# A change to a kernel

A Trainium2 kernel in raw Bass. Each change is traced through the code before it is run; then its result is given, and at the end why.

## The inputs

From the reference program:

~~~python
kernel_name = 'mk_gnn_resnorm_d4_gnn_r8_02e40a'
~~~

The reference program's inputs, by name, type and shape:

~~~text
x: float32 [6250, 160]
src: int32 [206250]
dst: int32 [206250]
edge_attr_16: float32 [206250, 16]
edge_attr_3: float32 [206250, 3]
edge_attr_4: float32 [206250, 4]
edge_attr_64: float32 [206250, 64]
node_vec1: float32 [6250, 1]
L0_gnn_W_skip0: float32 [64, 96]
L0_gnn_W_skip1: float32 [32, 32]
L0_gnn_W_nl0: float32 [64, 64]
L0_gnn_W_nl1: float32 [32, 32]
L0_gnn_W_fc1: float32 [64, 64]
L0_gnn_W_fc2: float32 [64, 224]
L0_gnn_W_out_s: float32 [96, 96]
L0_gnn_W_out_v: float32 [128, 32]
L1_gnn_gamma_s: float32 [64]
L1_gnn_beta_s: float32 [64]
L1_gnn_gamma_v: float32 [32]
L1_gnn_Ws_src: float32 [64, 64]
L1_gnn_Wv_src: float32 [32, 32]
L1_gnn_Ws_dst: float32 [64, 64]
L1_gnn_Wv_dst: float32 [32, 32]
L1_gnn_W_rbf: float32 [16, 224]
L1_gnn_W_alpha: float32 [96, 64]
L1_gnn_alpha_dot: float32 [1, 4, 16]
L1_gnn_Ws_val: float32 [96, 64]
L1_gnn_Wv_val: float32 [128, 32]
L1_gnn_Wg: float32 [64, 32]
L1_gnn_w2_ss: float32 [64]
L1_gnn_w2_sv: float32 [64]
L1_gnn_w2_vs: float32 [32]
L1_gnn_w2_vv0: float32 [32]
L1_gnn_w2_vv1: float32 [32]
L1_gnn_Ws_vlin: float32 [96, 64]
L1_gnn_Wv_vlin: float32 [128, 32]
L1_gnn_Wps: float32 [64, 64]
L1_gnn_Wpv: float32 [32, 32]
L2_gnn_wm000: float32 [64, 1, 64]
L2_gnn_wm011: float32 [64, 1, 32]
L2_gnn_wm101: float32 [32, 1, 32]
L2_gnn_wm110: float32 [32, 1, 64]
L2_gnn_lm0: float32 [64, 64]
L2_gnn_lm1: float32 [32, 32]
L2_gnn_wu000: float32 [64, 64, 64]
L2_gnn_wu011: float32 [64, 32, 32]
L2_gnn_wu101: float32 [32, 64, 32]
L2_gnn_wu110: float32 [32, 32, 64]
L2_gnn_lu0: float32 [64, 64]
L2_gnn_lu1: float32 [32, 32]
L3_gnn_Wm_ss: float32 [64, 64]
L3_gnn_Wm_vv: float32 [32, 64]
L3_gnn_Wm_sv: float32 [64, 32]
L3_gnn_Wm_vs: float32 [32, 32]
L3_gnn_Lm_s: float32 [64, 64]
L3_gnn_Lm_v: float32 [32, 32]
L3_gnn_Wu_ss: float32 [64, 64, 64]
L3_gnn_Wu_vv: float32 [32, 32, 64]
L3_gnn_Wu_sv: float32 [64, 32, 32]
L3_gnn_Wu_vs: float32 [32, 64, 32]
L3_gnn_Lu_s: float32 [64, 64]
L3_gnn_Lu_v: float32 [32, 32]
~~~

## The kernel

This version passes the check below. Parts that the changes do not touch are left out, as marked.

~~~python
from contextlib import ExitStack
import concourse.bass as bass
from concourse import mybir
F32 = mybir.dt.float32
I32 = mybir.dt.int32
BF16 = mybir.dt.bfloat16
ALU = mybir.AluOpType
ACT = mybir.ActivationFunctionType
AX = mybir.AxisListType
P = 128
N, E = 6250, 206250
NB = 2 * -(-N // (2 * P))
# ... lines 13 to 19 left out
D = CS + 3 * CV
ACC_ROWS = NP + P
ADD_TABLES = 2
SM_TABLES = 6
# ... lines 24 to 37 left out
SMW = 4 + 4 * HD
# ... lines 39 to 43 left out
class Tile:
    def __init__(self, i, j, unroll, number, off=0, held=None):
        self.i, self.j, self.unroll, self.number, self.off, self.held = i, j, unroll, number, off, held
# ... lines 47 to 59 left out
    def count(self, more=0, each=1):
        return self.value(each * self.unroll, each * (self.unroll * self.off + self.j) + more)
    def dma(self, before=0):
        return self.value(16, 16 * (self.off + 1 - before))
    def reuses(self, slots):
        return not self.first_turns() or self.unroll * (self.i + self.off) + self.j >= slots
def run_steps(eng, step, lag, unroll, number, held=(), peel=1):
    turns = number // unroll
    assert turns * unroll == number and lag <= unroll
    for i in range(peel):
        for j in range(unroll):
            step(Tile(i, j, unroll, number))
    with eng.Fori(peel, turns) as i:
        registers = {(a, c): eng.snap(eng.to_reg(i * a + c)) for a, c in held} or None
        for j in range(unroll):
            step(Tile(i, j, unroll, number, 0, registers))
    for j in range(lag):
        step(Tile(turns, j, unroll, number))
def edge_steps(eng, step, lag, held=()):
# ... lines 79 to 81 left out
def bcast(ap, shape):
    return ap.to_broadcast(list(shape))
class Phase:
# ... lines 85 to 102 left out
    def sem(self, name):
        s = self.ctx.enter_context(self.nc.semaphore(f"{self.name}_{name}"))
        self.sems.append(s)
        return s
    def sems_of(self, name, n):
        return [self.sem(f"{name}{k}") for k in range(n)]
def prepare(nc, g, A, own):
    with Phase(nc, "prep") as ph:
# ... lines 111 to 115 left out
        loaded, made, unit, stored, consts, rooted = (ph.sem(n) for n in ("loaded", "cast", "unit", "stored", "consts", "rooted"))
        towards = own[:, :, META:META + 3]
        with nc.Block() as block:
# ... lines 119 to 136 left out
            def _(dve):
# ... lines 138 to 144 left out
                dve.tensor_reduce(norm[:, :], square[:, :, :], AX.X, ALU.add).then_inc(unit, 1)
# ... lines 146 to 158 left out
def order_edges(nc, g, A, own, pay_rows, x, table):
    with Phase(nc, "order") as ph:
# ... lines 161 to 175 left out
        gran_i, gran_f, after = ph.sb("gran_i", [P, NG], I32), ph.sb("gran_f", [P, NG]), ph.sb("after", [P, NG])
# ... lines 177 to 184 left out
        wl, hid_ps, hid_set, w_ps, own_set = (ph.sem(n) for n in ("weights", "hid_ps", "hid_set", "w_ps", "own_set"))
        feat_in = ph.sems_of("feat_in", RING)
        earlier, work = scan, part[0]
        keys = [ph.sb(f"keys{k}", [P, 2 * P]) for k in range(RING // 2)]
        hit = [ph.sb(f"hit{k}", [P, 2 * P]) for k in range(2)]
        keys_in, hits, marked = ph.sems_of("keys_in", RING // 2), ph.sem("hits"), ph.sem("marked")
        WN = ph.sb("WN", [P, 2, D])
        row, rowT = ([ph.sb(f"{n}{k}", [P, 2 * P]) for k in range(2)] for n in ("row", "rowT"))
        mapped = [ph.sb(f"mapped{k}", [P, D]) for k in range(2)]
        nl, rows_blank, turned, turned_sb, map_ps, map_set = (ph.sem(n) for n in ("nl", "rows_blank", "turned", "turned_sb", "map_ps", "map_set"))
        row_in, stored = ph.sems_of("row_in", 2), ph.sems_of("stored", 2)
        consts, chained, counted, summed, afters, block_ps, tmp_set, ranked, stage_set, filled = (ph.sem(n) for n in (
# ... lines 197 to 200 left out
        with nc.Block() as block:
            @block.sync
            def _(sp):
# ... lines 204 to 206 left out
                def node(s):
                    if s.exists():
                        if s.reuses(2):
                            sp.wait_ge(turned, s.count(-1))
                        sp.dma_start(row[s.j][:, 0:D], x[bass.ds(s.t() * P, P), :]).then_inc(row_in[s.j], 16)
# ... lines 212 to 216 left out
                for k in range(2):
                    sp.wait_ge(stored[k], 16 * (NB // 2))
# ... lines 219 to 228 left out
            def _(pool):
# ... lines 230 to 236 left out
                for b in range(BLOCKS):
# ... lines 238 to 240 left out
                    pool.tensor_tensor(rank[:, :], rank[:, :], part[b % 2][:, :], ALU.add).then_inc(ranked, 1)
# ... lines 242 to 259 left out
            def _(pe):
                pe.wait_ge(nl, 16)
                pe.wait_ge(rows_blank, 1)
                def node(b):
                    pe.wait_ge(row_in[b.j], b.dma())
# ... lines 265 to 267 left out
                    pe.transpose(ps_h[b.j][:, P:2 * P], row[b.j][:, P:2 * P], g.ident[:, :]).then_inc(turned, 1)
# ... lines 269 to 275 left out
                pe.wait_ge(map_set, NB)
# ... lines 277 to 284 left out
                def step(s):
                    if s.exists():
                        t = s
                        pe.wait_ge(feat_in[t.j], t.dma())
# ... lines 289 to 300 left out
            def _(act):
                def node(b):
# ... lines 303 to 307 left out
                    if b.reuses(2):
                        act.wait_ge(stored[b.j], b.dma(1))
# ... lines 310 to 328 left out
            def _(dve):
# ... lines 330 to 336 left out
                dve.memset(row[1][:, D:2 * P], 0.0).then_inc(rows_blank, 1)
# ... lines 338 to 416 left out
                dve.tensor_tensor(g.put_i[:, :], work[:, :], g.key_f[:, :], ALU.add).then_inc(marked, 1)
                dve.wait_ge(marked, 3)
def edge_layer0(nc, g, table, pay_rows, meta_rows, acc):
# ... lines 420 to 422 left out
    with Phase(nc, "e0") as ph:
# ... lines 424 to 433 left out
        row_in, = g.pool_dmas["e0"]
        pay_in, meta_out = ph.sems_of("pay_in", RING), ph.sems_of("meta_out", RING)
        (consts, cleared, take_set, ext_set, same_set, scalars_set, along_set, sides_set, dots_set, cross_set, feats, sv_set, sums_ps,
         added) = (ph.sem(n) for n in (
# ... lines 438 to 445 left out
        with nc.Block() as block:
            @block.sync
            def _(sp):
                rows_of, meta_of = pay_rows.rearrange("(p t) w -> p t w", p=P), meta_rows.rearrange("(p t) w -> p t w", p=P)
                def step(s):
                    if s.exists():
                        if s.reuses(RING):
                            sp.wait_ge(meta_out[s.j], s.dma(1))
# ... lines 454 to 456 left out
                    if t.exists():
                        sp.wait_ge(pay_in[t.j], t.dma())
# ... lines 459 to 463 left out
            def _(pool):
                pool.iota(iota_i[:, :], pattern=[[1, P]], base=0, channel_multiplier=0).then_inc(consts, 1)
                def step(t):
# ... lines 467 to 473 left out
                    for q in range(QUAD):
                        pool.indirect_dma_start(out=rows[t.j][:, q, 0:D], out_offset=None, in_=table,
                                                in_offset=bass.IndirectOffsetOnAxis(ap=take[t.j][:, q:q + 1], axis=0)).then_inc(row_in[t.j], 16)
# ... lines 477 to 494 left out
            def _(act):
                def step(s):
# ... lines 497 to 500 left out
                    act.wait_ge(row_in[t.j], landed(t))
# ... lines 502 to 512 left out
            def _(dve):
# ... lines 514 to 517 left out
                def indices(t):
                    if t.reuses(RING):
                        dve.wait_ge(row_in[t.j], t.value(16 * QUAD, 16 * QUAD * t.off))
                    dve.wait_ge(pay_in[t.j], t.dma())
                    dve.tensor_copy(take[t.j][:, :].unsqueeze(2), pay[t.j][:, :, TO:TO + 1].bitcast(I32)).then_inc(take_set, 1)
                def products(t):
                    b, r, f, w = t.j % 2, rows[t.j], feat[t.j % 2], pay[t.j]
                    dve.wait_ge(row_in[t.j], landed(t))
# ... lines 526 to 530 left out
                    dve.tensor_tensor(same[b][:, :, :], bcast(iota[:, :].unsqueeze(1), (P, QUAD, P)),
                                      bcast(w[:, :, LO:LO + 1], (P, QUAD, P)), ALU.is_equal).then_inc(same_set, 1)
# ... lines 533 to 546 left out
                    dve.tensor_reduce(dots[:, :, :], along[:, :, :].rearrange("p q (c m) -> p q m c", c=3), AX.X, ALU.add).then_inc(dots_set, 1)
# ... lines 548 to 552 left out
                    dve.tensor_tensor(parts(f[:, :, CR:CR + 3 * CV], 3), parts(left[:, :, :], 3),
                                      bcast(w[:, :, 2 * CS + 2 * CV:WNUM].unsqueeze(2), (P, QUAD, 3, CV)), ALU.mult).then_inc(feats, 1)
                def step(s):
# ... lines 556 to 562 left out
                    if t.exists():
                        for k in range(PER):
# ... lines 565 to 569 left out
                            dve.tensor_tensor(at, at, sums[t.j % 2][k][:, 0:AGG0], ALU.add).then_inc(added, 1)
                run_steps(dve, step, 4, RING, STEPS, peel=2)
class Linked:
    def __init__(self, eng, sem, each):
        self.eng, self.sem, self.each, self.k = eng, sem, each, 0
    def start(self, item):
        self.item, self.k = item, 0
    def link(self, ins):
        self.k += 1
        ins.then_inc(self.sem, 1)
        self.eng.wait_ge(self.sem, self.item.count(self.k, self.each))
    def end(self):
        assert self.k == self.each, self.k
def layernorm(dve, chain, y, stats, out, squares, roots, item, nth, each):
# ... lines 584 to 586 left out
    dve.tensor_scalar(stats[:, 8:9], stats[:, 7:8], EPS, None, ALU.add).then_inc(squares, 1)
    dve.wait_ge(roots, item.count(nth, each))
    chain.link(dve.reciprocal(stats[:, 8:9], stats[:, 8:9]))
    return dve.tensor_scalar(out, y, stats[:, 6:7], stats[:, 8:9], ALU.subtract, ALU.mult)
def root(act, at, squares, roots, item, nth, each):
    act.wait_ge(squares, item.count(nth, each))
    act.activation(at, at, ACT.Sqrt).then_inc(roots, 1)
def load_matrix(eng, dst, src, sem):
    eng.dma_start(dst[:, :, :], src.rearrange("(k p) n -> p k n", p=P)).then_inc(sem, 16)
def nodes_after_0(nc, g, A, x, acc, x_out, src_table, combs):
    with Phase(nc, "n1") as ph:
# ... lines 598 to 600 left out
        row = [ph.sb(f"row{k}", [P, 2 * P]) for k in two]
# ... lines 602 to 616 left out
        (wl, scaled, blank, agg_set, agg_t, aggT_set, rowT_set, o_set, sig_set, chained, new_set, nrm_set,
         nrm_t, nrmT_set, c_set, out_set, upd_set, squares, roots) = (ph.sem(n) for n in names)
        row_in, stored = ph.sems_of("row_in", 2), ph.sems_of("stored", 2)
        PUTS = 2 + SM_TABLES
        with nc.Block() as block:
            @block.sync
            def _(sp):
# ... lines 624 to 628 left out
                def store(p):
                    where = bass.ds(p.t() * P, P)
                    sp.wait_ge(new_set, p.count(1))
# ... lines 632 to 636 left out
                def step(b):
                    where = bass.ds(b.t() * P, P)
                    if b.reuses(2):
                        sp.wait_ge(upd_set, b.count(-1))
                    sp.dma_start(row[b.j][:, 0:D], x[where, :]).then_inc(row_in[b.j], 16)
# ... lines 642 to 646 left out
                for k in two:
                    sp.wait_ge(stored[k], 16 * PUTS * (NB // 2))
            @block.tensor
            def _(pe):
                pe.wait_ge(scaled, 1)
                pe.wait_ge(blank, 1)
                def step(b):
                    pe.wait_ge(agg_set, b.count(1))
                    pe.wait_ge(row_in[b.j], b.dma())
# ... lines 656 to 663 left out
                    if b.reuses(2):
                        pe.wait_ge(upd_set, b.count(0))
# ... lines 666 to 684 left out
            def _(act):
# ... lines 686 to 691 left out
                def step(b):
# ... lines 693 to 698 left out
                    if b.reuses(2):
                        act.wait_ge(upd_set, b.count(-1))
# ... lines 701 to 722 left out
            def _(dve):
# ... lines 724 to 731 left out
                def step(b):
# ... lines 733 to 740 left out
                    dve.tensor_tensor(yb[:, :], yb[:, :], row[b.j][:, 0:D], ALU.add).then_inc(upd_set, 1)
                    dve.wait_ge(upd_set, b.count(1))
                    if b.reuses(2):
                        dve.wait_ge(stored[b.j], b.value(16 * PUTS, 16 * PUTS * b.off))
                    layernorm(dve, chain, yb[:, :], s, new[b.j][:, :], squares, roots, b, 1, 2).then_inc(new_set, 1)
                    dve.wait_ge(new_set, b.count(1))
# ... lines 747 to 753 left out
                    dve.tensor_scalar(s[:, 19:20], s[:, 17:18], 1.0 / CV, EPS, ALU.mult, ALU.add).then_inc(squares, 1)
                    dve.wait_ge(roots, b.count(2, 2))
# ... lines 756 to 761 left out
                    dve.tensor_tensor(nv[:, 0:CS], nv[:, 0:CS], bet[:, :], ALU.add).then_inc(nrm_set, 1)
                    chain.end()
                node_steps(dve, step)
def edge_layer1(nc, g, A, src_table, combs):
    SLOTS = SM_TABLES
    COUNTS = [(SLOTS, c) for c in range(-SLOTS, SLOTS + 1)] + [(16, 16 * c) for c in (-1, 0, 1)]
    with Phase(nc, "e1") as ph:
# ... lines 769 to 791 left out
        ps_m1, ps_m2, ps_a, ps_h, ps_x, ps_g = (ph.ps(n) for n in ("ps_m1", "ps_m2", "ps_a", "ps_h", "ps_x", "ps_g"))
        wl, made, wready, blank = (ph.sem(n) for n in ("weights", "made", "wready", "blank"))
        keys_in, rbf_in, yt_in = ph.sems_of("keys_in", SLOTS), ph.sems_of("rbf_in", SLOTS), ph.sems_of("yt_in", SLOTS)
        srow_in, crow_in, written = g.pool_dmas["e1"]
        (take_set, put_set, w_ps, mv_set, prods, sv1_set, by_y1_set, pairs_set, feats1, m1_t, m1T_set, a_ps, th_set, ra_set, sg_set,
         vv_set, lr_set, sv2_set, by_y2_set, feats2, m2_t, m2T_set, h_ps, masks, lw_set, lg_set, x_ps, mx_set, mn_set,
         dif_set, ex_set, kept, hw_set, scaled, g_ps, row_set, den_set) = (ph.sem(n) for n in (
# ... lines 799 to 805 left out
        with nc.Block() as block:
            @block.sync
            def _(sp):
# ... lines 809 to 823 left out
                run_steps(sp, step, 0, SLOTS, NT, COUNTS)
            @block.gpsimd
            def _(pool):
                def step(s):
# ... lines 828 to 836 left out
                    if t.exists():
                        pool.wait_ge(wl, 16 * 9)
                        if t.reuses(SLOTS):
                            pool.wait_ge(written[t.j], t.dma(1))
# ... lines 841 to 849 left out
                run_steps(pool, step, 5, SLOTS, NT, COUNTS)
# ... lines 851 to 853 left out
            def _(pe):
                pe.wait_ge(wl, 16 * 9)
                pe.matmul(ps_g[:, 0:CV], WvT[:, :], WG[:, :], start=True, stop=True).then_inc(made, 1)
                pe.wait_ge(wready, 1)
                pe.wait_ge(blank, 1)
                def turn(t, m, ps, ready, half, free, out):
                    pe.wait_ge(ready, t.count(1))
                    pe.wait_ge(half, t.count(1))
                    if t.reuses(1):
                        pe.wait_ge(free, t.count(0))
                    for c in range(4):
                        ins = pe.transpose(ps[:, c * P:(c + 1) * P], m[t.j % 2][:, c * P:(c + 1) * P], g.ident[:, :])
                    ins.then_inc(out, 1)
                def step(s):
                    a, b, c = s.back(2), s.back(3), s.back(4)
                    if c.exists():
                        k = c.j % 2
                        pe.wait_ge(lg_set, c.count(1))
                        if c.reuses(1):
                            pe.wait_ge(mx_set, c.count(0))
                        pe.matmul(ps_x[:, :].rearrange("p (h e) -> p h e", h=4), ident16[:, :],
                                  bcast(apart[k][:, :].unsqueeze(1), (P, 4, P)), start=True, stop=False)
                        for h in range(4):
                            ins = pe.matmul(ps_x[:, h * P:(h + 1) * P], bcast(lg[k][:, h:h + 1], (P, P)), g.ident[:, :],
                                            start=False, stop=h == 3)
                        ins.then_inc(x_ps, 1)
                    n = s.back(1)
                    if n.exists():
                        k = n.j % 2
                        pe.wait_ge(rbf_in[n.j], n.dma())
                        if n.reuses(2):
                            pe.wait_ge(feats1, n.count(-1))
                        pe.matmul(ps_w[k][:, 0:224], rbf[n.j][:, :], WR[:, :], start=True, stop=True).then_inc(w_ps, 1)
                    if a.exists():
                        turn(a, m1, ps_m1, feats1, sv1_set, m1T_set, m1_t)
                    if c.exists():
                        k = c.j % 2
                        pe.wait_ge(m2T_set, c.count(1))
                        if c.reuses(1):
                            pe.wait_ge(hw_set, c.count(0))
                        heads = ps_h[:, 0:4 * (HD - 1)].rearrange("p (h m) -> p h m", h=4)
                        pe.matmul(heads[:, :, 0:16], m2T[k][:, 0:P], WS2[:, :], start=True, stop=True)
                        for q in range(3):
                            ins = pe.matmul(heads[:, :, 16 + 8 * q:24 + 8 * q], m2T[k][:, (q + 1) * P:(q + 2) * P], WV2[:, :],
                                            start=True, stop=True)
                        ins.then_inc(h_ps, 1)
                    if b.exists():
                        turn(b, m2, ps_m2, feats2, sv2_set, m2T_set, m2_t)
                    if c.exists():
                        k = c.j % 2
                        pe.wait_ge(hw_set, c.count(1))
                        pe.wait_ge(den_set, c.count(1))
                        if c.reuses(1):
                            pe.wait_ge(row_set, c.count(0))
                        pe.matmul(ps_g[:, 0:4 * HD], same[k][:, :], hw[k][:, :], start=True, stop=True).then_inc(g_ps, 1)
                    if a.exists():
                        k = a.j % 2
                        pe.wait_ge(m1T_set, a.count(1))
                        if a.reuses(1):
                            pe.wait_ge(lr_set, a.count(0))
                        pe.matmul(ps_a[:, 0:160], m1T[k][:, 0:P], WS1[:, :], start=True, stop=True)
                        values = ps_a[:, 160:160 + 6 * CV].rearrange("p (r q m) -> p q r m", r=2, q=3)
                        for q in range(3):
                            ins = pe.matmul(values[:, q], m1T[k][:, (q + 1) * P:(q + 2) * P], bcast(WV1[:, :].unsqueeze(1), (P, 2, CV)),
                                            start=True, stop=True)
                        ins.then_inc(a_ps, 1)
                run_steps(pe, step, 4, SLOTS, NT, COUNTS)
            @block.scalar
            def _(act):
# ... lines 923 to 928 left out
                def step(s):
# ... lines 930 to 937 left out
                    if a.exists():
                        k = a.j % 2
                        act.wait_ge(yt_in[a.j], a.dma())
# ... lines 941 to 951 left out
                    if c.exists():
# ... lines 953 to 959 left out
                        act.activation(hw[k][:, :].rearrange("p (h m) -> p h m", h=4)[:, :, 0:1], dif[k][:, 0:4].unsqueeze(2), ACT.Exp).then_inc(den_set, 1)
# ... lines 961 to 972 left out
                run_steps(act, step, 4, SLOTS, NT, COUNTS)
            @block.vector
            def _(dve):
# ... lines 976 to 980 left out
                dve.tensor_copy(ident16[:, :], g.ident[:, :])
                dve.wait_ge(made, 1)
                dve.tensor_copy(WS1[:, 128:160], ps_g[:, 0:CV])
# ... lines 984 to 990 left out
                def by_y(t, out, v, done):
                    windows = bass.AP(v.tensor, v.offset, [v.ap[0], [CV, 3], [CV, 3], [1, CV]])
                    dve.tensor_tensor(out[:, :].rearrange("p (g c m) -> p g c m", g=3, c=3), windows,
                                      bcast(yt[t.j][:, 1:10].rearrange("p (g c) -> p g c", g=3).unsqueeze(3), (P, 3, 3, CV)),
# ... lines 995 to 1001 left out
                def step(s):
                    a, b, c = s.back(2), s.back(3), s.back(4)
                    ka, kb, kc = a.j % 2, b.j % 2, c.j % 2
                    row = crow[c.j]
                    if s.exists():
                        t = s
                        if t.reuses(SLOTS):
                            dve.wait_ge(srow_in[t.j], t.dma(1))
                            dve.wait_ge(crow_in[t.j], t.dma(1))
                        dve.tensor_copy(takes[0][t.j][:, :], g.key_i[0][:, bass.ds(t.t(), 1)])
                        dve.tensor_copy(takes[1][t.j][:, :], g.key_i[1][:, bass.ds(t.t(), 1)]).then_inc(take_set, 1)
                    if a.exists():
                        dve.wait_ge(srow_in[a.j], a.dma())
                        dve.wait_ge(crow_in[a.j], a.dma())
                        dve.tensor_tensor(mv[ka][:, 0:D], srow[a.j][:, :], crow[a.j][:, 0:D], ALU.add)
                        dve.tensor_tensor(mv[ka][:, D:D + 2 * CV], srow[a.j][:, CS:CS + 2 * CV], crow[a.j][:, CS:CS + 2 * CV], ALU.add).then_inc(mv_set, 1)
                        if a.reuses(SLOTS):
                            dve.wait_ge(written[a.j], a.dma(1))
                        dve.tensor_copy(put[a.j][:, :], g.put_i[:, bass.ds(a.t(), 1)]).then_inc(put_set, 1)
                    if a.exists():
# ... lines 1022 to 1027 left out
                        dve.tensor_tensor(qv[ka][:, :].rearrange("p (c m) -> p c m", c=3), mv[ka][:, CS:D].rearrange("p (c m) -> p c m", c=3),
                                          bcast(ps_w[ka][:, 2 * CS:2 * CS + CV].unsqueeze(1), (P, 3, CV)), ALU.mult).then_inc(prods, 1)
                        dve.wait_ge(yt_in[a.j], a.dma())
# ... lines 1031 to 1034 left out
                    if b.exists():
# ... lines 1036 to 1038 left out
                        dve.tensor_scalar(sg[kb][:, :], th[kb][:, :], 0.5, 0.5, ALU.mult, ALU.add).then_inc(sg_set, 1)
                    if a.exists():
# ... lines 1041 to 1044 left out
                        dve.tensor_tensor(vectors(m1[ka])[:, :, CS + CV:P], pairs[ka][:, CV:4 * CV].rearrange("p (c m) -> p c m", c=3),
                                          bcast(ps_w[ka][:, 2 * CS + 2 * CV:224].unsqueeze(1), (P, 3, CV)), ALU.mult).then_inc(feats1, 1)
                    if b.exists():
                        dve.wait_ge(ra_set, b.count(1))
                        dve.wait_ge(sg_set, b.count(1))
                        dve.tensor_tensor(vv[kb][:, :].rearrange("p (c m) -> p c m", c=5), ps_a[:, 160:320].rearrange("p (c m) -> p c m", c=5),
                                          bcast(sg[kb][:, CS:96].unsqueeze(1), (P, 5, CV)), ALU.mult).then_inc(vv_set, 1)
                        dve.scalar_tensor_tensor(out=lr[kb][:, :], in0=ps_a[:, 0:CS], scalar=0.2, in1=ra[kb][:, :], op0=ALU.mult, op1=ALU.add).then_inc(lr_set, 1)
# ... lines 1053 to 1065 left out
                    if c.exists():
                        dve.wait_ge(mx_set, c.count(1))
                        dve.tensor_tensor(mx[kc][:, 4:8], row[:, D:D + 4], mx[kc][:, 0:4], ALU.max).then_inc(mn_set, 1)
                    if c.exists():
# ... lines 1070 to 1073 left out
                        dve.tensor_tensor(dif[kc][:, 4:8], row[:, D:D + 4], mx[kc][:, 4:8], ALU.subtract).then_inc(dif_set, 1)
                    if c.exists():
                        dve.wait_ge(ex_set, c.count(1))
                        acc = row[:, D + 4:COMB].rearrange("p (h m) -> p h m", h=4)
                        dve.tensor_tensor(acc, acc, bcast(ex[kc][:, 4:8].unsqueeze(2), (P, 4, HD)), ALU.mult).then_inc(scaled, 1)
# ... lines 1079 to 1081 left out
                        dve.tensor_tensor(heads[:, :, 1:HD], ps_h[:, 0:4 * (HD - 1)].rearrange("p (h m) -> p h m", h=4),
                                          bcast(e4.unsqueeze(2), (P, 4, HD - 1)), ALU.mult).then_inc(hw_set, 1)
                    if b.exists():
                        dve.wait_ge(keys_in[b.j], b.dma())
# ... lines 1086 to 1089 left out
                        dve.tensor_reduce(lg[kb][:, :], lw[kb][:, :].rearrange("p (h m) -> p h m", h=4), AX.X, ALU.add).then_inc(lg_set, 1)
                    if c.exists():
                        dve.wait_ge(dif_set, c.count(1))
                        dve.tensor_copy(row[:, D:D + 4], mx[kc][:, 4:8]).then_inc(kept, 1)
                        dve.wait_ge(g_ps, c.count(1))
                        dve.wait_ge(scaled, c.count(1))
                        dve.tensor_tensor(row[:, D + 4:COMB], row[:, D + 4:COMB], ps_g[:, 0:4 * HD], ALU.add).then_inc(row_set, 1)
                run_steps(dve, step, 4, SLOTS, NT, COUNTS)
def nodes_after_1(nc, g, A, x, combs, x_out):
    with Phase(nc, "n2") as ph:
# ... lines 1100 to 1103 left out
        runs, row, agg, aggT, new = pair("runs", [P, SM_TABLES, SMW]), pair("row", [P, D]), pair("agg", [P, 2 * P]), pair("aggT", [P, 2 * P]), pair("new", [P, D])
        mx, wt, tot, y, stats = pair("mx", [P, 4]), pair("wt", [P, SM_TABLES, 4]), pair("tot", [P, 4 * HD]), pair("y", [P, D]), pair("stats", [P, 24])
        ps_a, ps_o = ph.ps("ps_a"), ph.ps("ps_o")
        wl, blank, dif_set, wt_set, agg_set, agg_t, aggT_set, o_set, upd_set, squares, roots, new_set, chained = (ph.sem(n) for n in (
            "weights", "blank", "dif_set", "wt_set", "agg_set", "agg_t", "aggT_set", "o_set", "upd_set", "squares", "roots", "new_set",
            "chained"))
        row_in, runs_in, stored = (ph.sems_of(n, 2) for n in ("row_in", "runs_in", "stored"))
        with nc.Block() as block:
            @block.sync
            def _(sp):
                load_matrix(sp, WP, A["w1_out"], wl)
                def store(p):
                    where = bass.ds(p.t() * P, P)
                    sp.wait_ge(new_set, p.count(1))
                    sp.dma_start(x_out[where, :], new[p.j][:, :]).then_inc(stored[p.j], 16)
                def step(b):
# ... lines 1120 to 1124 left out
                    if b.reuses(2):
                        sp.wait_ge(upd_set, b.count(-1))
                    sp.dma_start(row[b.j][:, :], x[where, :]).then_inc(row_in[b.j], 16)
# ... lines 1128 to 1132 left out
                for k in two:
                    sp.wait_ge(stored[k], 16 * (NB // 2))
            @block.tensor
            def _(pe):
                pe.wait_ge(wl, 16)
                pe.wait_ge(blank, 1)
                def step(b):
# ... lines 1140 to 1146 left out
                    if b.reuses(1):
                        pe.wait_ge(upd_set, b.count(0))
# ... lines 1149 to 1166 left out
            def _(dve):
# ... lines 1168 to 1171 left out
                def step(b):
# ... lines 1173 to 1176 left out
                    dve.tensor_tensor(wt[k][:, :, :], r[:, :, 0:4], bcast(mx[k][:, :].unsqueeze(1), (P, SM_TABLES, 4)), ALU.subtract).then_inc(dif_set, 1)
# ... lines 1178 to 1195 left out
                    dve.wait_ge(row_in[k], b.dma())
                    dve.scalar_tensor_tensor(out=y[k][:, :], in0=row[k][:, :], scalar=2.0, in1=ps_o[:, 0:D], op0=ALU.mult, op1=ALU.add).then_inc(upd_set, 1)
                    dve.wait_ge(upd_set, b.count(1))
                    if b.reuses(2):
                        dve.wait_ge(stored[k], b.value(16, 16 * b.off))
                    layernorm(dve, chain, y[k][:, :], stats[k], new[k][:, :], squares, roots, b, 1, 1).then_inc(new_set, 1)
# ... lines 1202 to 1204 left out
def edge_messages(nc, g, name, x, meta_rows, acc):
    STEPS = NTS // QUAD
    RING = 4
    with Phase(nc, name) as ph:
# ... lines 1209 to 1217 left out
        row_in, = g.pool_dmas[name]
        meta_in, consts, cleared, take_set, same_set, along, feats, scaled, sums_ps, added = (ph.sem(n) for n in (
# ... lines 1220 to 1225 left out
        with nc.Block() as block:
# ... lines 1227 to 1230 left out
            def _(pool):
                pool.iota(iota_i[:, :], pattern=[[1, P]], base=0, channel_multiplier=0).then_inc(consts, 1)
                def step(t):
# ... lines 1234 to 1240 left out
                    for q in range(QUAD):
                        pool.indirect_dma_start(out=rows[t.j][:, q, :], out_offset=None, in_=x,
                                                in_offset=bass.IndirectOffsetOnAxis(ap=take[t.j][:, q:q + 1], axis=0)).then_inc(row_in[t.j], 16)
                run_steps(pool, step, 0, RING, STEPS, [(RING, c) for c in range(1 - RING, RING + 1)])
            @block.tensor
            def _(pe):
# ... lines 1247 to 1262 left out
                run_steps(pe, step, 3, RING, STEPS, peel=2)
            @block.scalar
            def _(act):
                act.wait_ge(meta_in, 16)
                def step(s):
# ... lines 1268 to 1271 left out
                    act.wait_ge(row_in[t.j], landed(t))
# ... lines 1273 to 1279 left out
                run_steps(act, step, 3, RING, STEPS, peel=2)
            @block.vector
            def _(dve):
# ... lines 1283 to 1287 left out
                def step(s):
                    if s.exists():
                        if s.reuses(RING):
                            dve.wait_ge(row_in[s.j], s.value(16 * QUAD, 16 * QUAD * s.off))
                        dve.tensor_copy(take[s.j][:, :].unsqueeze(2), of(s, 1, 2).bitcast(I32)).then_inc(take_set, 1)
                    t = s.back(3)
                    if t.exists():
# ... lines 1295 to 1297 left out
                        dve.tensor_tensor(same[b][:, :, :], bcast(iota[:, :].unsqueeze(1), (P, QUAD, P)),
                                          bcast(of(t, 0, 1), (P, QUAD, P)), ALU.is_equal).then_inc(same_set, 1)
                        dve.wait_ge(row_in[t.j], landed(t))
                        towards = of(t, 2, 5).unsqueeze(3)
                        if t.reuses(1):
                            dve.wait_ge(feats, t.count(0))
                        dve.tensor_tensor(turned[:, :, :].rearrange("p q (c m) -> p q c m", c=3),
                                          rows[t.j][:, :, CS:D].rearrange("p q (c m) -> p q c m", c=3),
                                          bcast(towards, (P, QUAD, 3, CV)), ALU.mult).then_inc(along, 1)
                        dve.tensor_tensor(feat[b][:, :, SR:DOT].rearrange("p q (c m) -> p q c m", c=3),
                                          bcast(rows[t.j][:, :, 0:CS].unsqueeze(2), (P, QUAD, 3, CS)),
                                          bcast(towards, (P, QUAD, 3, CS)), ALU.mult)
                        dve.wait_ge(along, t.count(1))
                        dve.tensor_reduce(feat[b][:, :, DOT:CAT], turned[:, :, :].rearrange("p q (c m) -> p q m c", c=3), AX.X, ALU.add).then_inc(feats, 1)
                    t = s.back(4)
                    if t.exists():
                        for k in range(PER):
# ... lines 1315 to 1319 left out
                            dve.tensor_tensor(at, at, sums[t.j % 2][k][:, :].rearrange("p (h m) -> p h m", h=2)[:, :, 0:HALF], ALU.add).then_inc(added, 1)
                run_steps(dve, step, 4, RING, STEPS, peel=2)
def nodes_update(nc, g, A, name, mats, x, acc, x_out, scales, message_scales):
# ... lines 1323 to 1326 left out
    REST = CAT - 4 * P
    with Phase(nc, name) as ph:
# ... lines 1329 to 1331 left out
        WZ, WQ, WL, WM = ph.sb("WZ", [CS, 4 * CH]), ph.sb("WQ", [P, 40, CS]), ph.sb("WL", [P, 2, D]), ph.sb("WM", [P, CHUNKS, D])
        row, agg, a0T, rowT, accT, lastT = pair("row", [P, 2 * P]), pair("agg", [P, D]), pair("a0T", [CS, P]), pair("rowT", [P, 2 * P]), pair("accT", [P, 4 * P]), pair("lastT", [REST, P])
        own, ss = pair("own", [P, CAT]), pair("ss", [P, SQ])
        vv = ph.sb("vv", [P, 3 * CV * CV])
        turnedT = pair("turnedT", [P, CH])
        prod = ph.sb("prod", [P, 3 * 16 * 2 * CV])
        sums = pair("sums", [P, 3 * CV])
        y, stats, new = pair("y", [P, D]), pair("stats", [P, 24]), pair("new", [P, D])
        ps_z, ps_s, ps_l = ([ph.ps(f"{n}{k}") for k in two] for n in ("ps_z", "ps_s", "ps_l"))
        ps_t, ps_a = ph.ps("ps_t"), ph.ps("ps_a")
        (wl, ready, scaled, blank, turned, turned_sb, agg_ps, agg_set, z_ps, z_used, reduced, ss_set, vv_set, half_ps, half_sb,
         half_used, upd_set, squares, roots, new_set, linked, held) = (ph.sem(n) for n in (
             "weights", "ready", "scaled", "blank", "turned", "turned_sb", "agg_ps", "agg_set", "z_ps", "z_used", "reduced",
             "ss_set", "vv_set", "half_ps", "half_sb", "half_used", "upd_set", "squares", "roots", "new_set", "linked",
             "held"))
        row_in, stored = (ph.sems_of(n, 2) for n in ("row_in", "stored"))
        with nc.Block() as block:
            @block.sync
            def _(sp):
                sp.dma_start(WZ[:, :], A[mats + "_z"]).then_inc(wl, 16)
                load_matrix(sp, WQ, A[mats + "_pairs"], wl)
                load_matrix(sp, WL, A[mats + "_lin"], wl)
                load_matrix(sp, WM, A[mats + "_msg"], wl)
                def step(b):
                    if b.exists():
                        if b.reuses(2):
                            sp.wait_ge(upd_set, b.count(-1))
                        sp.dma_start(row[b.j][:, 0:D], x[bass.ds(b.t() * P, P), :]).then_inc(row_in[b.j], 16)
                    p = b.back(2)
                    if p.exists():
                        sp.wait_ge(new_set, p.count(1))
                        sp.dma_start(x_out[bass.ds(p.t() * P, P), :], new[p.j][:, :]).then_inc(stored[p.j], 16)
                run_steps(sp, step, 2, 2, NB)
                for k in two:
                    sp.wait_ge(stored[k], 16 * (NB // 2))
            @block.tensor
            def _(pe):
                pe.wait_ge(ready, 1)
                pe.wait_ge(blank, 1)
                def front(b):
                    k = b.j
                    pe.wait_ge(row_in[k], b.dma())
                    if b.reuses(1):
                        pe.wait_ge(turned_sb, b.count(0))
                        pe.wait_ge(agg_set, b.count(0))
                    for c in two:
                        pe.transpose(ps_t[:, c * P:(c + 1) * P], row[k][:, c * P:(c + 1) * P], g.ident[:, :])
                    pe.wait_ge(held, b.count(1))
                    pe.transpose(ps_t[0:REST, 2 * P:3 * P], own[k][:, 4 * P:CAT], g.ident[:, :])
                    for c in range(4):
                        ins = pe.transpose(ps_a[:, c * P:(c + 1) * P], own[k][:, c * P:(c + 1) * P], g.ident[:, :])
# ... lines 1383 to 1393 left out
                def turn_half(b, h):
# ... lines 1395 to 1400 left out
                    for c in range(4):
                        to = ps_s[h % 2][:, c * P:(c + 1) * P]
                        if h < 8:
                            at = (4 * (h % 2) + c) * P
                            ins = pe.transpose(to, ss[h // 2 % 2][:, at:at + P], g.ident[:, :])
                        else:
                            at = (4 * (h - 8) + c) * P
                            for k in range(3):
                                ins = pe.matmul(to, vv[:, k * CV * CV + at:k * CV * CV + at + P], g.ident[:, :], start=k == 0, stop=k == 2)
                    ins.then_inc(half_ps, 1)
                def contract_half(b, h):
                    pe.wait_ge(half_sb, b.count(h + 1, HALVES))
                    for c in range(4):
                        ins = pe.matmul(ps_l[b.j][:, 0:CS], turnedT[h % 2][:, c * P:(c + 1) * P], WQ[:, 4 * h + c, :],
                                        start=False, stop=h == HALVES - 1 and c == 3)
                    ins.then_inc(half_used, 1)
                def columns(b, n):
# ... lines 1418 to 1421 left out
                def step(s):
                    b = s.back(1)
                    if b.exists():
# ... lines 1425 to 1427 left out
                        columns(b, 0)
                        columns(b, 1)
                        if b.reuses(2):
                            pe.wait_ge(upd_set, b.count(-1))
                        for c in two:
                            pe.matmul(ps_l[k][:, 0:D], rowT[k][:, c * P:(c + 1) * P], WL[:, c, :], start=c == 0, stop=False)
                        for h in range(HALVES):
# ... lines 1435 to 1441 left out
                            if h == 6:
                                columns(b, 2)
                                columns(b, 3)
# ... lines 1445 to 1447 left out
                run_steps(pe, step, 1, 2, NB)
            @block.scalar
            def _(act):
# ... lines 1451 to 1461 left out
                def front(b):
                    k = b.j
                    act.wait_ge(turned, b.count(1))
                    if b.reuses(2):
                        act.wait_ge(half_used, b.count(-HALVES, HALVES))
# ... lines 1467 to 1474 left out
                def step(s):
                    b, p = s.back(1), s.back(2)
                    if b.exists():
                        for h in range(HALVES):
                            if h == 5 and p.exists():
                                root(act, stats[p.j][:, 8:9], squares, roots, p, 1, 1)
                            act.wait_ge(half_ps, b.count(h + 1, HALVES))
                            if h >= 2 or b.reuses(1):
                                act.wait_ge(half_used, b.count(h - 1, HALVES))
# ... lines 1484 to 1488 left out
                    else:
                        if s.exists():
                            front(s)
                            messages(s)
                        if p.exists():
                            root(act, stats[p.j][:, 8:9], squares, roots, p, 1, 1)
                run_steps(act, step, 2, 2, NB)
            @block.gpsimd
            def _(pool):
                def step(b):
                    if b.reuses(2):
                        pool.wait_ge(turned, b.count(-1))
                    pool.tensor_copy(own[b.j][:, :], acc[:, bass.ds(b.t() * CAT, CAT)]).then_inc(held, 1)
                run_steps(pool, step, 0, 2, NB)
            @block.vector
            def _(dve):
                for k in two:
                    ins = dve.memset(row[k][:, D:2 * P], 0.0)
                ins.then_inc(blank, 1)
                links = Linked(dve, linked, 5)
                def pair_products(b):
                    k = b.j
                    dve.wait_ge(row_in[k], b.dma())
                    dve.wait_ge(agg_set, b.count(1))
                    for q in range(4):
                        if q >= 2 or b.reuses(1):
                            dve.wait_ge(half_ps, b.count(2 * q - 2 if q >= 2 else 2 * q + 6 - HALVES, HALVES))
                        dve.tensor_tensor(ss[q % 2][:, :].rearrange("p (u v) -> p u v", u=16),
                                          bcast(row[k][:, 16 * q:16 * (q + 1)].unsqueeze(2), (P, 16, CS)),
                                          bcast(agg[k][:, 0:CS].unsqueeze(1), (P, 16, CS)), ALU.mult).then_inc(ss_set, 1)
                    if b.reuses(1):
                        dve.wait_ge(half_ps, b.count(0, HALVES))
                    dve.tensor_tensor(vv[:, :].rearrange("p (c u v) -> p c u v", c=3, u=CV),
                                      bcast(row[k][:, CS:D].rearrange("p (c u) -> p c u", c=3).unsqueeze(3), (P, 3, CV, CV)),
                                      bcast(agg[k][:, CS:D].rearrange("p (c v) -> p c v", c=3).unsqueeze(2), (P, 3, CV, CV)),
                                      ALU.mult).then_inc(vv_set, 1)
                def finish(b):
                    k = b.j
                    links.start(b)
                    dve.wait_ge(half_used, b.count(HALVES, HALVES))
                    dve.scalar_tensor_tensor(out=y[k][:, :], in0=row[k][:, 0:D], scalar=2.0, in1=ps_l[k][:, 0:D],
                                             op0=ALU.mult, op1=ALU.add).then_inc(upd_set, 1)
                    dve.wait_ge(upd_set, b.count(1))
                    dve.wait_ge(reduced, b.count(2, 2))
                    links.link(dve.tensor_tensor(y[k][:, CS:D], y[k][:, CS:D], sums[k][:, :], ALU.add))
                    if b.reuses(2):
                        dve.wait_ge(stored[k], b.value(16, 16 * b.off))
                    layernorm(dve, links, y[k][:, :], stats[k], new[k][:, :], squares, roots, b, 1, 1).then_inc(new_set, 1)
                    links.link(dve.memset(stats[k][:, 21:22], 0.0))
                    links.end()
                def vector_products(b):
                    k = b.j
                    out = prod[:, :].rearrange("p (c w t) -> p c w t", c=3, t=2 * CV)
                    for n in range(4):
                        dve.wait_ge(z_ps, b.count(n + 1, 4))
                        half, term = n // 2, n % 2
                        if half or b.reuses(1):
                            dve.wait_ge(reduced, b.count(half - 1 + 1 if half else 0, 2))
                        other = (row if term else agg)[k][:, CS:D].rearrange("p (c m) -> p c m", c=3)
                        dve.tensor_tensor(out[:, :, :, term * CV:(term + 1) * CV],
                                          bcast(ps_z[term][:, :].rearrange("p (w m) -> p w m", w=16).unsqueeze(1), (P, 3, 16, CV)),
                                          bcast(other.unsqueeze(2), (P, 3, 16, CV)), ALU.mult).then_inc(z_used, 1)
                        if term:
                            dve.wait_ge(z_used, b.count(n + 1, 4))
                            dve.tensor_reduce(sums[k][:, :].rearrange("p (c w) -> p c w", c=3)[:, :, 16 * half:16 * (half + 1)],
                                              out, AX.X, ALU.add).then_inc(reduced, 1)
# ... lines 1555 to 1562 left out
                run_steps(dve, step, 2, 2, NB)
class Globals:
    pass
def build(nc, A, out):
# ... lines 1567 to 1572 left out
    with ExitStack() as ctx:
        sb = allocate(ctx)
        g = Globals()
        g.ident, g.blk = sb("ident", [P, P]), sb("blk", [P, NG], I32)
        rings = {"order": (6, ("sent", "sent_pads")), "e0": (4, ("row_in",)), "e1": (SM_TABLES, ("srow_in", "crow_in", "written")),
                 "e2": (4, ("row_in",)), "e3": (4, ("row_in",))}
        g.pool_dmas = {phase: [[ctx.enter_context(nc.semaphore(f"{phase}_{stream}{k}")) for k in range(ring)] for stream in streams]
# ... lines 1580 to 1585 left out
        with ExitStack() as early:
# ... lines 1587 to 1590 left out
            g.before, g.waste, g.waste_i = sb("before", [P, P]), sb("waste", [P, 1]), sb("waste_i", [P, 1], I32)
# ... lines 1592 to 1595 left out
            with ExitStack() as summing:
                acc = allocate(summing)("acc0", [P, NB * AGG0])
# ... lines 1598 to 1601 left out
        acc = allocate(ctx)("acc", [P, NB * CAT])
# ... lines 1603 to 1700 left out
~~~

## The check

Each version is built for the chip and then run in the instruction-level simulator with its race detector on. The run must end, and the outputs must be finite and agree with the reference within bounds. A version can fail by a data race, a semaphore race, a deadlock, NaN or inf, wrong values, a read of memory that it has not written, or a refusal by the build. The simulator fills memory that was never written with NaN and refuses most reads of bytes that still belong to an earlier tile. The race detector takes semaphore waits and drains, with what follows from them, as order. Queue order serves between TensorE's matmuls and transposes, except in the row-tile case below; on another engine it does not order a compute instruction's write after an earlier compute instruction's read, whatever the distance. It also counts as data races, when nothing orders them, two engines on one PSUM bank and 32-partition quadrant, reads included; two matmuls from different row tiles of one tiling mode into one bank and quadrant; and two Pool instructions in which different Q7 cores both read or both write the same 16 partitions, the cores being counted from each operand's start partition. A wait on an engine's compute instruction covers its earlier compute instructions. Most reads of SBUF or PSUM bytes last written under another tensor's name are refused, padding included.

## Change 1, to the kernel above

~~~diff
--- before.py
+++ after.py
@@ -864,6 +864,9 @@
                     for c in range(4):
                         ins = pe.transpose(ps[:, c * P:(c + 1) * P], m[t.j % 2][:, c * P:(c + 1) * P], g.ident[:, :])
                     ins.then_inc(out, 1)
+                def fill(columns):
+                    pe.matmul(ps_g[:, 2 * P:2 * P + columns].rearrange("p (k n) -> p k n", n=columns // 2), g.ident[:, :],
+                              bcast(g.ident[:, 0:columns // 2].unsqueeze(1), (P, 2, columns // 2)), start=True, stop=True)
                 def step(s):
                     a, b, c = s.back(2), s.back(3), s.back(4)
                     if c.exists():
@@ -885,6 +888,7 @@
                             pe.wait_ge(feats1, n.count(-1))
                         pe.matmul(ps_w[k][:, 0:224], rbf[n.j][:, :], WR[:, :], start=True, stop=True).then_inc(w_ps, 1)
                     if a.exists():
+                        fill(192)
                         turn(a, m1, ps_m1, feats1, sv1_set, m1T_set, m1_t)
                     if c.exists():
                         k = c.j % 2
@@ -901,6 +905,7 @@
                         turn(b, m2, ps_m2, feats2, sv2_set, m2T_set, m2_t)
                     if c.exists():
                         k = c.j % 2
+                        fill(256)
                         pe.wait_ge(hw_set, c.count(1))
                         pe.wait_ge(den_set, c.count(1))
                         if c.reuses(1):
~~~

### Trace

1. Hunks in order.
   - `fill(columns)` is defined: one fp32 matmul into `ps_g`, columns 256 to 256+columns, with `g.ident` as stationary operand and a repeated slice of `g.ident` as moving operand, `start=True, stop=True`, no semaphore.
   - `fill(192)` is put before `turn(a, ...)`.
   - `fill(256)` is put before the waits on `hw_set` and `den_set` that precede the `g_ps` matmul.

2. Shapes. `fill(192)` writes columns 256 to 447 as [P, 2, 96]; `fill(256)` writes 256 to 511 as [P, 2, 128]. Columns 0 to 511 in fp32 make 2048 bytes, one bank, so neither leaves it if `ps_g` spans a bank (its allocator is not printed). The heads hold 16 + 3·8 = 40 columns, so HD is 41 and `ps_g[:, 0:4 * HD]` ends at column 164. No bytes overlap. The operands resemble the existing `bcast(apart[k]...)` matmul, and `g.ident` is already read by the transposes.

3. Accumulation bits. Does `start=True` spoil a group that is open in `ps_g`? The two existing writers are single matmuls with `start=True, stop=True`, so no partial sum is waiting. The Trainium skill's PSUM page says the flag clears bits and not data; columns 0 to 163 therefore keep their values.

4. Who else touches the `ps_g` bank? At the start the vector engine does `dve.tensor_copy(WS1[:, 128:160], ps_g[:, 0:CV])`. PE then waits on `wready`, whose increment is in omitted lines. In the loop the vector engine reads it in `dve.tensor_tensor(row[:, D + 4:COMB], row[:, D + 4:COMB], ps_g[:, 0:4 * HD], ALU.add).then_inc(row_set, 1)`, over all 128 partitions. The skill's PSUM page treats PE writing and VectorE reading one bank and quadrant as a collision, even at disjoint columns. Each fill therefore needs order against that read.

5. First trips. In steps s=2 and s=3, `fill(192)` runs with a=0 and a=1; no loop read has yet happened. In step 4, c=0: `fill(192)` and `fill(256)` come before the first `g_ps`, and the vector read waits `g_ps >= 1`. PE's `g_ps` matmul follows them in queue order, so that read is after them.

6. Step 5: c=1, b=2, a=3, n=4. The read of `ps_g` for c=0 is the vector engine's last instruction of its step 4. Which PE waits come between the `g_ps` of step 4 and the `fill(192)` of step 5?
   - End of step 4, a=2: `m1T_set` and `lr_set` at a.count(0), meaning tile 1. Tile 1 is b of step 4, and `lr_set` is issued there well before the `row_set` instruction.
   - Step 5, c=1: `lg_set` at 2. Tile 1 was b in step 4, and its `lg_set` reduction stands directly before the final c block of step 4, so it precedes the `row_set` add.
   - `mx_set` at 1 is for tile 0. The vector engine waits for it before `mn_set`, also earlier in step 4 than the add.
   - n=4: `rbf_in` is a DMA, and `feats1` at n.count(-1) is 3, tiles 0 to 2, reached in vector step 4 before the add.
   
   None of these covers `row_set` reaching 1.

7. Could `m1T_set` cover it indirectly? Its value for a=2 follows `m1_t` of tile 2, which PE issued in step 4 ahead of `g_ps`. Whichever engine raises it, the printed need is only that transpose; the copying lines are omitted. The add itself waits on `g_ps` and `scaled`, with nothing holding PE meanwhile. The wait that does cover it, `pe.wait_ge(row_set, c.count(0))`, comes later in step 5, after both fills.

8. Does the `turn` after `fill(192)` help? Its `pe.wait_ge(ready, t.count(1))` asks `feats1` for tile 3, a vector instruction of step 5, hence after the add of step 4. That orders `fill(256)` of step 5 behind the read, but `fill(192)` is issued before that wait. A later wait orders nothing before it.

9. Middle trip: step s, `fill(192)` against the read for tile s-5, the same pattern every time. Last trips: when a no longer exists, `fill(256)` can still be covered by `turn(b, ...)` with its `feats2` wait; in the final step, with only c, the printed waits are `lg_set`, `mx_set`, `m2T_set` and `hw_set` at c.count(0), all belonging before the preceding add. That fill looks exposed as well.

10. Weighing. No added wait can form a cycle, values land in unused columns, and the shapes fit. The unordered pair is `fill(192)` in step 5 and the vector add reading `ps_g` for tile 0, one bank, all four quadrants. It recurs every step, so the race detector should report a PSUM bank conflict first.

Verdict before the run: it fails with a data race (chance of passing: 4 in 100).

### Result

The version failed with a data race.

~~~text
PsumBankConflict: PSUM bank conflict (core 0): DVE READ(e1_ps_g) and the earlier PE WRITE(e1_ps_g) both use PSUM bank 7, partitions 0-31, and nothing orders them: the earlier instruction is PE instruction #4410 and engine DVE is only synchronized with PE instructions through #4399.
Prior Instruction I-4865 :  PE Matmult out=[dt.float32@e1_ps_g_set+256:[[512, 128], [1, 192]]] in=[dt.float32@ident_set:[[128, 128], [0, 2], [1, 96]], dt.float32@ident_set:[[128, 128], [1, 128]]] start_tensor_calc=True stop_tensor_calc=True tile_size=(128, 128) tile_position=(0, 0) 
Current Instruction I-5906 : DVE TensorTensor wait:S[e1_scaled]>=1 out=[dt.float32@e1_crow0_set+164:[[328, 128], [1, 164]]] in=[dt.float32@e1_crow0_set+164:[[328, 128], [1, 164]], dt.float32@e1_ps_g_set:[[512, 128], [1, 164]]] op=AluOpType.add  update:S[e1_row_set]++1
~~~

## Trying a fix

Steps 6 and 9 found it: PE #4410 is step 5's `fill(192)`, +256, 192 columns; DVE's I-5906 reads `e1_ps_g`, bank 7, for tile 0, synchronized only through #4399, its `g_ps` matmul. Both fills need the previous tile's `row_set` first; one wait ahead covers both.

~~~diff
--- before.py
+++ after.py
@@ -888,4 +888,6 @@
                             pe.wait_ge(feats1, n.count(-1))
                         pe.matmul(ps_w[k][:, 0:224], rbf[n.j][:, :], WR[:, :], start=True, stop=True).then_inc(w_ps, 1)
+                    if c.exists() and c.reuses(1):
+                        pe.wait_ge(row_set, c.count(0))
                     if a.exists():
                         fill(192)
~~~

The read for the previous tile now ends before either fill, also in the last steps that hold only `c`. The next read waits on `g_ps`, which follows both fills in the queue. The wait cannot close a cycle: the vector engine's previous step needs only PE work of earlier steps. `c.count(0)` is already used in this loop. What remains is a left-out line that touches `ps_g`, or the setup copy before `wready`; both look unlikely. Chance of passing: 93 in 100.

The patched version passed the check.

The run confirms that the added wait closes the reported pair; the patched version was not run on a chip. It cures the fault and keeps both fills. It gives up the overlap of `fill(192)` with the previous tile's add. Where `a` exists, `turn`'s `feats1` wait already ordered `fill(256)`, so the new wait matters to that call at most in the last steps, without `a`; only the very last of them holds `c` alone, not several as the try's plural says. In those steps the wait also holds the `h_ps` matmuls until the previous add. The later wait on `row_set` is now redundant.

## Why change 1 failed

The check counts two engines on one bank and 32-partition quadrant, disjoint columns included. Before the change, the loop's `g_ps` matmul stood behind the wait on `row_set`, which follows the vector read.

A chip would be harmed wherever the two overlap in time: the Trainium skill's PSUM page says such a collision raises an error and colliding reads mostly return wrong data, disjoint columns included. No chip run that shows such an overlap is printed.

The trace in hindsight. The forecast was right. Step 6 decided it, and step 8 confirms that the later `feats1` wait comes too late.

One overstatement, in step 10: "It recurs every step". The call stands under `if a.exists()`, and step 5 itself finds no earlier loop read in steps 2 and 3, so that pair runs only from step 5 until `a` ends.

Steps 4 and 7 touch left-out lines (the increments of `wready` and `m1T_set`). The result settles that no hidden wait covered this pair. Step 9's tail hazard with `fill(256)` was not tested alone and rests partly on the unseen writers of `m2T_set` and `feats2`; the patched version keeps that call and puts the `row_set` wait before it.

To carry over. When a matmul is added to a PSUM bank and 32-partition quadrant that another engine reads or writes, find a wait before it that follows that engine's last access, and see that its next access waits for the matmul, even when the columns are disjoint. A wait standing later on the TensorE queue does not protect it.
